# A change to a kernel

A Trainium2 kernel in raw Bass. Each change is traced through the code before it is run; then its result is given, and at the end why.

## The inputs

From the reference program:

~~~python
kernel_name = 'mk_prb_d1_jaxref_r4_f2e13b'
~~~

The reference program's inputs, by name, type and shape:

~~~text
L0_attn_x: float32 [16, 512, 256]
L0_attn_w_qkv: float32 [768, 256]
L0_attn_w_out: float32 [256, 256]
L0_ffn_wqkv: float32 [2, 256, 1536]
L0_ffn_q_scale: float32 [2, 64]
L0_ffn_k_scale: float32 [2, 64]
L0_ffn_wo: float32 [2, 512, 256]
L0_ffn_ln_g: float32 [2, 256]
L0_ffn_ln_b: float32 [2, 256]
L0_ffn_w1: float32 [2, 256, 1364]
L0_ffn_b1: float32 [2, 1364]
L0_ffn_w2: float32 [2, 682, 256]
L0_ffn_b2: float32 [2, 256]
~~~

## The kernel

This version passes the check below. Parts that the changes do not touch are left out, as marked.

~~~python
from contextlib import ExitStack
import numpy as np
import concourse.bass as bass
from concourse import mybir
ALU = mybir.AluOpType
ACT = mybir.ActivationFunctionType
AX = mybir.AxisListType
F32, F16, BF16, I32 = mybir.dt.float32, mybir.dt.float16, mybir.dt.bfloat16, mybir.dt.int32
P = 128
WSCALE = 1024.0
KBOOST = 32.0
EPS = 1e-5
# ... lines 13 to 18 left out
    def up(self, I, n=1):
        self.seen[I.id] = self.seen.get(I.id, 0) + n
        return self.sem, n
    def at(self, I, n):
        return self.sem, I.b * self.per + (n + 1)
# ... lines 24 to 30 left out
class Section:
    def __init__(self, name, steps, loop=None):
        self.name, self.steps, self.loop = name, steps, loop
class PsumPlan:
    def __init__(self, pools, sections, tiles_of, outer, slow):
# ... lines 36 to 38 left out
        for sec in sections:
# ... lines 40 to 42 left out
            last_step = {(step[1].id, key): n for n, step in enumerate(sec.steps["PE"]) for key, _, _ in tiles_of(step)}
            f0, e0 = dict(fills), dict(frees)
            for n, step in enumerate(sec.steps["PE"]):
# ... lines 46 to 59 left out
            rounds = sec.loop[1] - sec.loop[0] if sec.loop else 1
            self.per_loop[sec.name] = {s: (fills[s] - f0[s], frees[s] - e0[s]) for s in slots}
            for s in slots:
                fills[s] = f0[s] + rounds * (fills[s] - f0[s])
                frees[s] = e0[s] + rounds * (frees[s] - e0[s])
        self.per_outer = {s: (fills[s], frees[s]) for s in slots}
ENGINES = ("PE", "ACT", "DVE", "POOL", "SP")
def woven(order, **streams):
    found = {}
    for engine in ENGINES:
        found[engine] = []
        for word in (order if isinstance(order, str) else order[engine]).split():
            stream, step = word.split(".")
            kind, *r = step.split(",")
            if stream in streams:
                found[engine].append((kind, streams[stream], *[int(v) for v in r]))
    return found
def joined(*parts):
    return {engine: [step for part in parts for step in part[engine]] for engine in ENGINES}
# ... lines 79 to 109 left out
class Walk:
    def __init__(self, phase, eng, name, batches_per_outer=0):
        self.ph, self.eng, self.name, self.bpo = phase, eng, name, batches_per_outer
    def run(self, steps, layer=None):
        for sec in self.ph.sections:
            if sec.loop:
                with self.eng.Fori(sec.loop[0], sec.loop[1]) as i:
# ... lines 117 to 131 left out
    def _count(self, s, base, which):
        v = base
        if self.sec.loop:
            v = v + (self.i - self.sec.loop[0]) * self.ph.plan.per_loop[self.sec.name][s][which]
# ... lines 136 to 141 left out
    def is_free(self, *key):
        s, _, frees, _ = self.ph.plan.tile[(self.sec.name, self.I.id) + key]
        return At((self.ph.free[s], self._count(s, frees, 1) + 1), frees)
    def is_drained(self, *key):
        s, _, frees, n_free = self.ph.plan.tile[(self.sec.name, self.I.id) + key]
        return At((self.ph.free[s], self._count(s, frees + n_free, 1) + 1), frees + n_free)
    def wait(self, a, b):
        if a[0] is b[0]:
            self.eng.wait_ge(*max(a, b, key=lambda at: at.count))
        else:
            self.eng.wait_ge(*a)
            self.eng.wait_ge(*b)
# ... lines 154 to 166 left out
def rope_tables(T, Dh):
    half = Dh // 2
    inv = (np.float32(1.0) / np.float32(10000.0) ** (np.arange(half, dtype=np.float32) / np.float32(half))).astype(np.float32)
    ang = (np.arange(T, dtype=np.float32)[None, :] * inv[:, None]).astype(np.float64)
    freq = (np.arange(P) // (P // 2 // half)) % half
# ... lines 172 to 197 left out
def full_attention_phase(nc, counts, x, w_qkv, w_out, out, attn_res):
    B, T, D = x.shape
    NT, NC = T // P, D // P
    H = 16
    DH = D // H
# ... lines 203 to 209 left out
    S = P // 2
# ... lines 211 to 213 left out
    last = B - 1
    order = {
        "PE": """T.M2,3,0,0 B.M1,0,0 B.M1,0,1 T.M2,3,0,1 T.M2,3,1,0 T.M2,3,1,1 T.MV,3,0,0 T.MV,3,0,1 B.M1,1,0 T.MV,3,1,0 T.MV,3,1,1
               T.M2,3,2,0 B.M1,1,1 B.M1,2,0 T.M2,3,2,1 B.M1,2,1 T.MV,3,2,0 T.MV,3,2,1 T.M2,3,3,0 T.M2,3,3,1 B.M1,3,0 T.MV,3,3,0
               B.M1,3,1 B.M1,4,0 A.XT B.M1,4,1 B.MM,0 T.MV,3,3,1 T.MO,3 B.M1,5,0 B.M1,5,1 A.PQ,0 T.MT A.PQ,1 B.M1,6,0 T.MP B.M2,0,0,0
               B.M2,0,0,1 B.M1,6,1 B.MV,0,0,0 B.MV,0,0,1 B.M2,0,1,0 B.M1,7,0 B.M2,0,1,1 B.M1,7,1 B.M2,0,2,0 B.M2,0,2,1 B.MV,0,1,0
               B.MV,0,1,1 B.M1,8,0 B.M2,0,3,0 B.M1,8,1 B.MM,1 B.M1,9,0 A.PV B.M1,9,1 B.M2,0,3,1 B.MV,0,2,0 B.MV,0,2,1 B.M1,10,0
# ... lines 221 to 225 left out
        "ACT": """T.M2,3,0,0 T.M2,3,0,1 T.M2,3,1,0 T.M2,3,1,1 T.MV,3,0,0 T.MV,3,0,1 T.MV,3,1,0 T.MV,3,1,1 T.M2,3,2,0 T.M2,3,2,1
               T.MV,3,2,0 T.MV,3,2,1 T.M2,3,3,0 T.M2,3,3,1 A.XT B.MM,0 T.MV,3,3,0 T.MV,3,3,1 T.MT A.SP,0 B.M2,0,0,0 B.M2,0,0,1
               B.MV,0,0,0 B.MV,0,0,1 B.M2,0,1,0 B.M2,0,1,1 B.M2,0,2,0 B.M2,0,2,1 B.MV,0,1,0 B.MV,0,1,1 B.M2,0,3,0 B.MM,1 A.PV
               B.M2,0,3,1 B.MV,0,2,0 B.MV,0,2,1 B.M2,1,0,0 A.SP,1 B.M2,1,0,1 B.MV,0,3,0 B.MV,0,3,1 B.M2,1,1,0 B.M2,1,1,1 B.MV,1,0,0
# ... lines 230 to 232 left out
        "DVE": """B.M1,0,0 B.M1,0,1 A.LN,0 B.M1,1,0 B.M1,1,1 B.M1,2,0 B.M1,2,1 A.LN,2 B.M1,3,0 B.M1,3,1 B.M1,4,0 A.XT B.M1,4,1 B.M1,5,0
               T.MO,3 B.M1,5,1 A.PQ,0 T.MT A.PQ,1 B.M1,6,0 T.MP B.M1,6,1 B.M1,7,0 B.M1,7,1 B.M1,8,0 B.M1,8,1 B.M1,9,0 B.M1,9,1
               B.M1,10,0 B.M1,10,1 B.M1,11,0 B.M1,11,1 B.MO,0 B.M1,12,0 B.M1,12,1 B.M1,13,0 B.M1,13,1 B.M1,14,0 B.M1,14,1 B.M1,15,0
               B.M1,15,1 B.MO,1 B.MO,2""",
        "POOL": """A.LN,1 A.PQ,0 A.PQ,1 A.SP,0 A.SP,1""",
        "SP": """A.LX T.XR A.LS B.MM,0 A.ST,0 A.ST,1 B.MM,1 A.ST,2 T.MP A.ST,3 A.ST,4 B.MM,2 A.ST,5 A.ST,6 A.ST,7 B.MM,3""",
    }
    def a(name, par, add, first=False):
        return Inst(name, par, add, first)
    sections = [
        Section("start", woven(order, A=a("A_0", 0, lambda i: 0, True))),
        Section("first", joined(woven(order, B=a("B_0", 0, lambda i: 0), A=a("A_1", 1, lambda i: 1)),
                                woven(order, B=a("B_1", 1, lambda i: 1), T=a("T_0", 0, lambda i: 0), A=a("A_2", 0, lambda i: 2)))),
        Section("pairs", joined(woven(order, B=a("B_even", 0, lambda i: i * 2), T=a("T_odd", 1, lambda i: i * 2 - 1),
                                      A=a("A_odd", 1, lambda i: i * 2 + 1)),
                                woven(order, B=a("B_odd", 1, lambda i: i * 2 + 1), T=a("T_even", 0, lambda i: i * 2),
                                      A=a("A_even", 0, lambda i: i * 2 + 2))), loop=(1, B // 2 - 1)),
        Section("end", joined(woven(order, B=a("B_14", 0, lambda i: last - 1), T=a("T_13", 1, lambda i: last - 2),
                                    A=a("A_15", 1, lambda i: last)),
                              woven(order, B=a("B_15", 1, lambda i: last), T=a("T_14", 0, lambda i: last - 1)),
                              woven(order, T=a("T_15", 1, lambda i: last)))),
    ]
    pools = {"pair": ["p0", "p1", "p2"], "acc": ["o0", "o1"]}
    def tiles_of(step):
        kind, I, *r = step
        return {
            "XT": lambda: [(("XT",), "pair", 1)],
            "PQ": lambda: [(("PQ", *r), "pair", 1)],
            "PV": lambda: [(("PV",), "pair", 1)],
# ... lines 262 to 269 left out
    with ExitStack() as ctx:
# ... lines 271 to 275 left out
        wq_h, wq_l = sb("wq_h", [P, NC, 3 * D], F16), sb("wq_l", [P, NC, 3 * D], F16)
        wo_h, wo_l = sb("wo_h", [P, NC, D], F16), sb("wo_l", [P, NC, D], F16)
        cos_t, sin_t = sb("cos", [P, T], F32), sb("sin", [P, 2, T], F32)
        ident, identf = sb("ident", [P, P], F16), sb("identf", [P, P], F32)
        xin, xr = sb("xin", [P, NT, D], F32), sb("xr", [P, NT, D], F32)
        res, xn = sb("res", [P, NT, D], F32), sb("xn", [P, NT, D], F32)
# ... lines 282 to 291 left out
        OT = [sb(f"OT{r}", [P, T], F32) for r in range(2)]
        rden, on = sb("rden", [P, NT * HG], F32), sb("on", [P, NT, D], F32)
        oT_h, oT_l = sb("oT_h", [P, NC, T], F16), sb("oT_l", [P, NC, T], F16)
        mark_r = sb("mark_r", [1, 1], F32)
        mark_v = sb("mark_v", [1, 1], F32)
        stage_q = QT[1][:, :, :].rearrange("p h t -> p (h t)").bitcast(F32)[:, 0:NC * 3 * D].rearrange("p (c n) -> p c n", c=NC)
        stage_o = QT[1][:, :, :].rearrange("p h t -> p (h t)").bitcast(F32)[:, NC * 3 * D:NC * 4 * D].rearrange("p (c n) -> p c n", c=NC)
# ... lines 299 to 318 left out
        def _(pe):
            w = Walk(ph, pe, "PE")
# ... lines 321 to 324 left out
            def xt(I):
                pe.wait_ge(*xn_ready.at(I, NT))
                pe.wait_ge(*w.is_free("XT"))
                for c in range(NC):
                    for t in range(NT):
                        mm = pe.transpose(psum[w.slot("XT")][:, c * T + t * P:c * T + (t + 1) * P],
                                          xn[:, t, c * P:(c + 1) * P], identf[:])
                mm.then_inc(*w.fills("XT"))
            def pq(I, i):
                w.wait(w.is_drained("XT"), w.is_free("PQ", i))
                for half in range(2):
                    n0 = i * D + half * P
                    for c in range(NC):
                        for k, (a_, b_) in enumerate(((wq_h, xT_h), (wq_l, xT_h), (wq_h, xT_l))):
                            mm = pe.matmul(psum[w.slot("PQ", i)][:, half * T:(half + 1) * T], a_[:, c, n0:n0 + P], b_[:, c, :],
                                           start=(c == 0 and k == 0), stop=(c == NC - 1 and k == 2))
                mm.then_inc(*w.fills("PQ", i))
            def pv(I):
                pe.wait_ge(*w.is_free("PV"))
                for t in range(NT):
                    for c in range(NC):
                        for k, (a_, b_) in enumerate(((xT_h, wq_h), (xT_h, wq_l), (xT_l, wq_h))):
                            mm = pe.matmul(psum[w.slot("PV")][:, t * D:(t + 1) * D], a_[:, c, t * P:(t + 1) * P],
                                           b_[:, c, 2 * D:3 * D], start=(c == 0 and k == 0), stop=(c == NC - 1 and k == 2))
                mm.then_inc(*w.fills("PV"))
            def m1(I, h, u):
                if h == u == 0:
                    pe.wait_ge(*stacked.at(I, stacked.per))
                pe.wait_ge(*w.is_free("M1", h, u))
                pr, t = h // 2, 2 * (h % 2) + u
                for e in range(2):
                    mm = pe.matmul(psum[w.slot("M1", h, u)][:, e * T:(e + 1) * T],
                                   QT[I.par][e * S:e * S + KR, pr, t * P:(t + 1) * P], KT[I.par][e * S:e * S + KR, pr, :],
                                   start=True, stop=True)
                mm.then_inc(*w.fills("M1", h, u))
            def mmax(I, g):
                w.wait(w.is_drained("M1", (g + 1) * HG - 1, NT // 2 - 1), w.is_free("MM", g))
# ... lines 362 to 365 left out
            def m2(I, g, kt, u):
                if kt == u == 0:
                    pe.wait_ge(*mrow_done.at(I, 32 * (g + 1)))
                pe.wait_ge(*w.is_free("M2", g, kt, u))
                pr = g * HG // 2 + u
                for e in range(2):
                    rows = slice(e * S, e * S + KR + 1)
# ... lines 373 to 375 left out
            def mv_(I, g, kt, u):
                if kt == u == 0:
                    pe.wait_ge(*w.is_free("MV", g))
                pe.wait_ge(*w.is_drained("M2", g, kt, u))
# ... lines 380 to 386 left out
            def mo(I, g):
                w.wait(w.is_drained("MV", g), w.is_free("MO", g))
                for t in range(NT):
                    mm = pe.transpose(psum[w.slot("MO", g)][:, t * P:(t + 1) * P], OT[g % 2][:, t * P:(t + 1) * P], identf[:])
                mm.then_inc(*w.fills("MO", g))
            def mt(I):
                w.wait(w.is_drained("MO", NG - 1), w.is_free("MT"))
# ... lines 394 to 398 left out
            def mp(I):
                w.wait(w.is_drained("MT"), w.is_free("MP"))
                for t in range(NT):
                    for c in range(NC):
                        for k, (a_, b_) in enumerate(((oT_h, wo_h), (oT_h, wo_l), (oT_l, wo_h))):
                            mm = pe.matmul(psum[w.slot("MP")][:, t * D:(t + 1) * D], a_[:, c, t * P:(t + 1) * P],
                                           b_[:, c, :], start=(c == 0 and k == 0), stop=(c == NC - 1 and k == 2))
                mm.then_inc(*w.fills("MP"))
            w.run({"XT": xt, "PQ": pq, "PV": pv, "M1": m1, "MM": mmax, "M2": m2, "MV": mv_, "MO": mo, "MT": mt, "MP": mp})
        @block.scalar
        def _(act):
            w = Walk(ph, act, "ACT")
            act.wait_ge(w_loaded, 16)
            act.activation(wq_h[:, :, 0:D], stage_q[:, :, 0:D], ACT.Copy, scale=WSCALE * DH ** -0.5).then_inc(w_hi, 1)
            act.activation(wq_h[:, :, D:3 * D], stage_q[:, :, D:3 * D], ACT.Copy, scale=WSCALE).then_inc(w_hi, 1)
# ... lines 414 to 417 left out
            def xt(I):
                act.wait_ge(*w.is_full("XT"))
                act.activation(xT_h[:].rearrange("p c t -> p (c t)"), psum[w.slot("XT")][:, :], ACT.Copy)\
                    .then_inc(*xT_h_ready.up(I))
            def pv(I):
                if I.id not in ("A_0", "A_1"):
                    act.wait_ge(*rden_late.before(I, 2))
                act.wait_ge(*w.is_full("PV"))
                act.activation(vm[I.par][:, :, :, 0:DH], psum[w.slot("PV")][:, :].rearrange("p (t h d) -> p t h d", t=NT, h=H),
                               ACT.Copy, scale=1 / WSCALE).then_inc(*w.frees("PV"))
# ... lines 428 to 447 left out
            def mv_(I, g, kt, u):
# ... lines 449 to 451 left out
                act.activation(OT[g % 2][:], psum[w.slot("MV", g)][:, :], ACT.Copy)\
# ... lines 453 to 457 left out
            w.run({"XT": xt, "PV": pv, "SP": sp_, "MM": mmax, "M2": m2, "MV": mv_, "MT": mt})
        @block.vector
        def _(dve):
            w = Walk(ph, dve, "DVE")
            dve.wait_ge(w_hi, 1)
            dve.scalar_tensor_tensor(wq_l[:, :, 0:D], stage_q[:, :, 0:D], WSCALE * DH ** -0.5, wq_h[:, :, 0:D],
                                     ALU.mult, ALU.subtract).then_inc(w_lo, 1)
            dve.wait_ge(w_hi, 2)
            dve.scalar_tensor_tensor(wq_l[:, :, D:3 * D], stage_q[:, :, D:3 * D], WSCALE, wq_h[:, :, D:3 * D],
# ... lines 467 to 470 left out
            for m in KT:
                for e in range(2):
                    dve.memset(m[e * S + S // 2:(e + 1) * S, :, :], 1.0).then_inc(const_done, 1)
# ... lines 474 to 481 left out
            def ln_statistics(I, link):
# ... lines 483 to 486 left out
                dve.memset(mark_v[:], 0.0)
# ... lines 488 to 497 left out
            def xt(I):
                dve.wait_ge(*xT_h_ready.at(I, 1))
                dve.tensor_tensor(xT_l[:].rearrange("p c t -> p (c t)"), psum[w.slot("XT")][:, :],
                                  xT_h[:].rearrange("p c t -> p (c t)"), ALU.subtract)\
                    .then_inc(*w.frees("XT"))
# ... lines 503 to 537 left out
            w.run({"LN": ln, "XT": xt, "PQ": pq, "M1": m1, "MO": mo, "MT": mt, "MP": mp})
        @block.gpsimd
        def _(pool):
# ... lines 541 to 563 left out
            def pq(I, i):
                pool.wait_ge(*w.is_drained("PQ", i))
# ... lines 566 to 569 left out
            w.run({"LN": ln, "PQ": pq, "SP": sp_})
        @block.sync
        def _(sp):
            hold = lambda at: stop(sp, at, sp_held)
            w = Walk(ph, sp, "SP")
# ... lines 575 to 581 left out
            def stack(I, k):
                i, pair = divmod(k, 4)
                dst, order_ = ((QT, (hi, lo, hi)), (KT, (hi, hi, lo)))[i]
                e, half = divmod(pair, 2)
# ... lines 586 to 588 left out
                for part, src in enumerate(order_):
                    r0 = e * S + part * DH + half * HB
                    sp.dma_start(dst[I.par][r0:r0 + HB, :, :], src[i][e * S:(e + 1) * S, half, :]).then_inc(*stacked.up(I, 16))
# ... lines 592 to 601 left out
            def mmax(I, g):
                hold(w.is_drained("MM", g))
                for e in range(2):
                    sp.dma_start(QT[I.par][e * S + KR:e * S + KR + 1, g * HG // 2:(g + 1) * HG // 2, :],
                                 mT[e * HG // 2:(e + 1) * HG // 2, :]).then_inc(*mrow_done.up(I, 16))
            def mp(I):
                hold(w.is_drained("MP"))
                sp.dma_start(res_v[I.b], res[:]).then_inc(*res_stored.up(I, 16))
            w.run({"LX": lx, "XR": xr_, "LS": ls, "ST": stack, "MM": mmax, "MP": mp})
            end = Inst("after", 0, None)
            end.b = B
            hold(xn_stored.at(end, 0))
            hold(res_stored.at(end, 0))
    return ph.measured()
def layers_phase(nc, counts, wqkv, q_scale, k_scale, wo, ln_g, ln_b, w1, b1, w2, b2, out, attn_res):
    B, T, D = out.shape
    L = wqkv.shape[0]
    NT, NC = T // P, D // P
    W = P
    INNER = wo.shape[1]
    H = 8
    DH = INNER // H
    NP_ = H // 2
    HID = w2.shape[1]
    NF = -(-HID // P)
    TAIL = HID - (NF - 1) * P
    NK = 2 * (NT - 1) * W + W
    G32 = 32
    HALF = P // 2
    base_cos, base_sin = xpos_tables(T, DH, W, 8.0)
    cos_d = nc.inline_tensor(base_cos, name="xpos_cos").ap()
    sin_d = nc.inline_tensor(base_sin, name="xpos_sin").ap()
    last_only = np.zeros((L, 1), np.float32)
# ... lines 635 to 648 stand in the diff
        "SP": """F.W2,0 A.XT N.LX F.W2,1 F.W2,2 C.XR N.XH""",
    }
    a = lambda n, add: Inst(n, 0, add)
    prep = a("prep", lambda i: 0)
    sections = [
# ... lines 654 to 664 stand in the diff
    def tiles_of(step):
        kind, I, *r = step
        return {
            "WB": lambda: [(("WB",), "pair", 1)],
            "XT": lambda: [(("XT",), "pair", 1)],
            "QK": lambda: [(("QK", *r), "pair", 1)],
            "V": lambda: [(("V", *r), "pair", 1)],
            "ST": lambda: [(("STa", *r), "pair", 1), (("STb", *r), "pair", 1)],
            "L1": lambda: [(("L1", 2 * r[0] + e), "pair", 1) for e in range(2)],
            "LM": lambda: [(("LM",), "pair", 1)],
            "L2": lambda: [(("L2", 2 * r[0] + e), "pair", 1) for e in range(2)],
            "PV": lambda: [(("PV", *r), "pair", 1)],
            "OT": lambda: [(("OT", *r), "pair", 1)],
            "WO": lambda: [(("WO",), "pair", 1 if r[0] == 0 else None)],
            "XH": lambda: [(("XH",), "pair", 1)],
            "W1": lambda: [(("W1", *r), "pair", 1)],
            "W2": lambda: [(("W2",), "pair", 1 if r[0] == 0 else None)],
        }.get(kind, lambda: [])()
    with ExitStack() as ctx:
        def sb(name, shape, dt):
            return ctx.enter_context(nc.sbuf_tensor("f_" + name, shape, dt))
        ph = Phase(nc, ctx, "f", counts, pools, sections, tiles_of, outer=L, slow={"QK": 2.5})
        psum = {s: ctx.enter_context(nc.psum_tensor("f_" + s, [P, 1024], F32)) for s in pools["pair"]}
        wq_h, wq_l = sb("wq_h", [P, NC, 3 * INNER], F16), sb("wq_l", [P, NC, 3 * INNER], F16)
        wo_h, wo_l = sb("wo_h", [P, NP_, D], F16), sb("wo_l", [P, NP_, D], F16)
        w1_h, w1_l = sb("w1_h", [P, NC, 2 * HID], F16), sb("w1_l", [P, NC, 2 * HID], F16)
        wt_h, wt_l = [sb(n, [P, NC, HALF + TAIL], F16) for n in ("wt_h", "wt_l")]
        w2_h, w2_l = sb("w2_h", [P, NF, D], F16), sb("w2_l", [P, NF, D], F16)
        cos_t, sin_t = sb("cos", [P, NT, 2, DH], F32), sb("sin", [P, NT, 2, DH], F32)
        qk_scale, lng, lnb = sb("qk_scale", [P, 2, DH], F32), sb("lng", [P, NC], F32), sb("lnb", [P, NC], F32)
        b1_t, bias, b2_t = sb("b1", [P, 2, NF], F32), sb("bias", [P, 2, NF], F32), sb("b2", [P, D], F32)
# ... lines 696 to 698 left out
        xs = sb("xs", [P, NT, D], F32)
# ... lines 700 to 710 left out
        Pall = sb("Ph", [P, 4, 2, NK], F16)
        Pp = [Pall[:, r] for r in range(4)]
        rden, on = sb("rden", [P, NP_, 2, NT], F32), sb("on", [P, NT, INNER], F32)
        oT_h, oT_l = sb("oT_h", [P, NP_, T], F16), sb("oT_l", [P, NP_, T], F16)
        x1, x1s, xb = sb("x1", [P, NT, D], F32), sb("x1s", [P, NT, D // 2], F32), sb("xb", [P, NT, D], F32)
        stats, mv = sb("stats", [P, NT, 2, 6], F32), sb("mv", [P, NT, 2], F32)
        var, rstd, tmp = sb("var", [P, NT], F32), sb("rstd", [P, NT], F32), sb("tmp", [P, NT], F32)
        xh = sb("xh", [P, NT, D], F32)
        xhT_h, xhT_l = sb("xhT_h", [P, NC, T], F16), sb("xhT_l", [P, NC, T], F16)
        G, hp_ = [[sb(f"{n}{r}", [P, T], F32) for r in range(k)] for n, k in (("G", 2), ("hp", 3))]
        hT_h, hT_l = sb("hT_h", [P, NF, T], F16), sb("hT_l", [P, NF, T], F16)
        ar, xr = xh, sb("xr", [P, NT, D], F32)
        mark_v, mark_p = sb("mark_v", [1, 1], F32), sb("mark_p", [1, 1], F32)
        mark_l = sb("mark_l", [1, H], F32)
        mark_x, mark_h = sb("mark_x", [1, 1], F32), sb("mark_h", [1, 1], F32)
        st_q = qkt[:].rearrange("p h t -> p (h t)").bitcast(F32)[:, 0:NC * 3 * INNER].rearrange("p (c n) -> p c n", c=NC)
        st_1 = Pall[:].rearrange("p r e k -> p (r e k)").bitcast(F32)[:, 0:NC * 2 * HID].rearrange("p (c n) -> p c n", c=NC)
        st_2 = hT_h[:].rearrange("p f t -> p (f t)").bitcast(F32).rearrange("p (f n) -> p f n", f=NF)
        st_o = u[0][:].rearrange("p (f n) -> p f n", f=NP_)
        S = ph.new_signal
        wq_loaded, w1_loaded, wo_loaded, tables_loaded = S("wq_loaded"), S("w1_loaded"), S("wo_loaded"), S("tables_loaded")
        w_hi, w_lo, w1_scaled, tables_done = S("w_hi"), S("w_lo"), S("w1_scaled"), S("tables_done")
        x_loaded, xT_h_ready, sq_ready, rn_link = S("x_loaded"), S("xT_h_ready"), S("sq_ready"), S("rn_link")
        bt_used, u_ready, hi_ready, ss_ready, stack_ready = S("bt_used"), S("u_ready"), S("hi_ready"), S("ss_ready"), S("stack_ready")
        rden_ready, oT_h_ready = S("rden_ready"), S("oT_h_ready")
        negm_ready = S("negm_ready")
        rn_ready = S("rn_ready")
        x1_ready, shifted, ar_loaded, xb_ready, z_ready = S("x1_ready"), S("shifted"), S("ar_loaded"), S("xb_ready"), S("z_ready")
        ln_link, xh_ready, xhT_h_ready = S("ln_link"), S("xh_ready"), S("xhT_h_ready")
# ... lines 740 to 745 stand in the diff
        N_CONST, N_MASK = 7, 12
        out_v = out.rearrange("b (t p) d -> b p t d", p=P)
        res_v = attn_res.rearrange("b (t p) d -> b p t d", p=P)
        block = ctx.enter_context(nc.Block())
        def q_hi(r):
            return qst[r][:].rearrange("p h (s d) -> p (h s) d", s=2).rearrange("p (c x) d -> p c x d", x=4)[:, :, 0::3, :]
        def q_lo(r):
            return qst[r][:].rearrange("p h (s d) -> p (h s) d", s=2).rearrange("p (c x) d -> p c x d", x=4)[:, :, 1:3, :]
        def layer_inst(layer):
            I = Inst("layer", 0, None)
            I.b = layer
            return I
        def rows(f):
            return P if f < NF - 1 else TAIL
        def hidden(g, f):
            return slice(g * HID + f * P, g * HID + f * P + rows(f))
        @block.tensor
        def _(pe):
            w = Walk(ph, pe, "PE", B)
            pe.wait_ge(const_done, N_CONST)
            pe.wait_ge(mask_done, N_MASK)
            def weight_bias(I):
                K = layer_inst(w.layer)
                pe.wait_ge(*w1_loaded.at(K, w1_loaded.per))
                pe.wait_ge(*w.is_free("WB"))
                for g in range(2):
                    for f in range(NF):
                        for c in range(NC):
                            mm = pe.matmul(psum[w.slot("WB")][0:rows(f), g * NF + f:g * NF + f + 1],
# ... lines 775 to 778 left out
            def to_columns(key, src, ready):
                pe.wait_ge(*ready)
                pe.wait_ge(*w.is_free(key))
# ... lines 782 to 786 left out
            def xt(I):
                to_columns("XT", xs, x_loaded.at(I, 16))
            def qk(I, t):
                pe.wait_ge(*xT_ready.at(I, 1))
                pe.wait_ge(*w.is_free("QK", t))
                project("QK", t, (0, INNER))
# ... lines 793 to 800 left out
            def v_(I, t):
                pe.wait_ge(*xT_ready.at(I, 1))
                pe.wait_ge(*w.is_free("V", t))
                project("V", t, (2 * INNER,))
            def st(I, t):
                for key, ready, parts in (("STa", q_lo_ready, (qst, khh)), ("STb", stack_ready, (klt,))):
                    pe.wait_ge(*ready.at(I, t + 1))
                    pe.wait_ge(*w.is_free(key, t))
# ... lines 809 to 814 left out
            def l1(I, hp):
                w.wait(w.is_drained("STa", NT - 1), w.is_free("L1", 2 * hp))
                pe.wait_ge(*w.is_free("L1", 2 * hp + 1))
                tiles = [psum[w.slot("L1", 2 * hp + e)] for e in range(2)]
# ... lines 819 to 823 left out
                for n in range(NT):
                    lo = 1 if n == 0 else 0
                    for e, ps in enumerate(tiles):
                        half = slice(e * HALF, (e + 1) * HALF)
                        mm = pe.matmul(ps[:, (2 * n + lo) * W:2 * (n + 1) * W], QT[half, 2 * hp + e, n * W:(n + 1) * W],
                                       KH[half, 2 * hp + e, (n - 1 + lo) * W:(n + 1) * W], start=False, stop=True, skip_group_check=True)
                        if n == NT - 1:
                            mm.then_inc(*w.fills("L1", 2 * hp + e))
            def lm(I):
                pe.wait_ge(*negm_ready.at(I, 1))
                pe.wait_ge(*w.is_free("LM"))
                ps = psum[w.slot("LM")][:, :].bitcast(BF16)
                for t in range(NT):
                    mm = pe.transpose(ps[:, t * P:(t + 1) * P], negm4[:, t].rearrange("p g h -> p (g h)"), identb[:])
                mm.then_inc(*w.fills("LM"))
            def l2(I, hp):
                w.wait(w.is_drained("LM"), w.is_free("L2", 2 * hp))
                pe.wait_ge(*w.is_free("L2", 2 * hp + 1))
                def dst(e, j):
                    return psum[w.slot("L2", 2 * hp + e)][:, 2 * j * W:2 * j * W + min(2 * W, T - j * W)]
                def q(j):
                    return slice(j * W, j * W + min(2 * W, T - j * W))
                for j0 in range(2):
                    for e in range(2):
                        for j in (j0, j0 + 2):
                            g = slice((2 * e + j // 2) * G32, (2 * e + j // 2 + 1) * G32)
                            pe.matmul(dst(e, j), sel[g, 2 * hp + e, :], mT[g, q(j)], start=(j0 == 0), stop=False, skip_group_check=True)
                for e in range(2):
                    h = 2 * hp + e
                    for j in range(NT):
                        pe.matmul(dst(e, j), KH[:, h, j * W:(j + 1) * W], QT[:, h, q(j)], start=False, stop=False, skip_group_check=True)
                for j in range(NT):
                    for e in range(2):
                        half = slice(e * HALF, (e + 1) * HALF)
                        mm = pe.matmul(dst(e, j), KL[half, hp, j * W:(j + 1) * W], QT[half, 2 * hp + e, q(j)], start=False, stop=True,
                                       skip_group_check=True)
                        if j == NT - 1:
                            mm.then_inc(*w.fills("L2", 2 * hp + e))
            def pv(I, hp):
                pe.wait_ge(*p_lo_ready.at(I, 2 * hp + 2))
                pe.wait_ge(*w.is_free("PV", hp))
                for e in range(2):
                    h = 2 * hp + e
                    for t in range(NT):
                        for j in range(max(t - 1, 0), t + 1):
                            at = 2 * j + t - j
                            dst = psum[w.slot("PV", hp)][:, e * T + t * (DH + 1):e * T + (t + 1) * (DH + 1)]
                            p_hi, p_lo = [Pp[h % 4][:, part, at * W:(at + 1) * W] for part in range(2)]
                            pe.matmul(dst, p_hi, vl[:, j, h, 0:DH + 1], start=(t == 0), stop=False, skip_group_check=True)
                            pe.matmul(dst[:, 0:DH], p_hi, vl[:, j, h, DH + 1:], start=False, stop=False, skip_group_check=True)
# ... lines 874 to 880 stand in the diff
                                          on[:, t, c * P:(c + 1) * P], identf[:])
                mm.then_inc(*w.fills("OT", half))
            def to_rows(key, tiles, cs, n_k, parts, w_h, w_l):
                for t in tiles:
                    for c in cs:
                        for k, (a_, b_) in enumerate(((parts[0], w_h), (parts[0], w_l), (parts[1], w_h))):
                            mm = pe.matmul(psum[w.slot(key)][:, t * D:(t + 1) * D], a_[:, c, t * P:(t + 1) * P], b_[:, c, :],
                                           start=(c == 0 and k == 0 and t % 2 == 0), stop=(c == n_k - 1 and k == 2),
                                           skip_group_check=True)
                return mm
            def wo_(I, c):
                pe.wait_ge(*w.is_drained("OT", c // 2))
                if c == 0:
                    pe.wait_ge(*w.is_free("WO"))
                mm = to_rows("WO", range(NT), (c,), NP_, (oT_h, oT_l), wo_h, wo_l)
                if c == NP_ - 1:
                    mm.then_inc(*w.fills("WO"))
            def xh_(I):
                to_columns("XH", xh, xh_ready.at(I, 1))
            def w1_(I, f):
                pe.wait_ge(*xhT_ready.at(I, 1))
                pe.wait_ge(*w.is_free("W1", f))
                if f == NF - 1:
                    for c in range(NC):
                        for k, (a_, b_) in enumerate(((wt_h, xhT_h), (wt_l, xhT_h), (wt_h, xhT_l))):
                            mm = pe.matmul(psum[w.slot("W1", f)][0:HALF + TAIL, 0:T], a_[:, c, :], b_[:, c, :],
                                           start=(c == 0 and k == 0), stop=(c == NC - 1 and k == 2))
                    mm.then_inc(*w.fills("W1", f))
                    return
                for g in range(2):
                    for c in range(NC):
                        for k, (a_, b_) in enumerate(((w1_h, xhT_h), (w1_l, xhT_h), (w1_h, xhT_l))):
                            mm = pe.matmul(psum[w.slot("W1", f)][0:rows(f), g * T:(g + 1) * T], a_[:, c, hidden(g, f)], b_[:, c, :],
                                           start=(c == 0 and k == 0), stop=(c == NC - 1 and k == 2))
                mm.then_inc(*w.fills("W1", f))
            def w2_(I, part):
                if part == 0:
                    pe.wait_ge(*w.is_free("W2"))
                pe.wait_ge(*hl_ready.at(I, NF * (part + 1) // 3))
                mm = to_rows("W2", range(NT), range(NF * part // 3, NF * (part + 1) // 3), NF, (hT_h, hT_l), w2_h, w2_l)
                if part == 2:
                    mm.then_inc(*w.fills("W2"))
            with pe.Fori(0, L) as layer:
                w.run({"WB": weight_bias, "XT": xt, "QK": qk, "V": v_, "ST": st, "L1": l1, "LM": lm, "L2": l2, "PV": pv,
                       "OT": ot, "WO": wo_, "XH": xh_, "W1": w1_, "W2": w2_}, layer)
        @block.scalar
        def _(act):
# ... lines 928 to 943 left out
            def xt(I):
                act.wait_ge(*v_hi_ready.before(I, 1))
                act.wait_ge(*w.is_full("XT"))
                act.activation(xT_h[:, :, 1:T + 1], psum[w.slot("XT")][:, :].rearrange("p (c t) -> p c t", c=NC), ACT.Copy)\
                    .then_inc(*xT_h_ready.up(I))
            def qk(I, t):
                act.wait_ge(*w.is_full("QK", t))
                if t > 0:
                    act.wait_ge(*ss_ready.at(I, t))
                act.activation(sq[:], psum[w.slot("QK", t)][:, :], ACT.Square).then_inc(*sq_ready.up(I))
            def v_(I, t):
                act.wait_ge(*w.is_full("V", t))
                act.activation(vl[:, t, :, 0:DH], psum[w.slot("V", t)][:, 0:INNER].rearrange("p (h d) -> p h d", h=H), ACT.Copy,
# ... lines 957 to 972 left out
            def lm(I):
                act.wait_ge(*w.is_full("LM"))
                act.activation(mT[:], psum[w.slot("LM")][:, :].bitcast(BF16)[:, 0:T], ACT.Copy).then_inc(*w.frees("LM"))
            def l2(I, hp):
                for h in (2 * hp, 2 * hp + 1):
                    act.wait_ge(*w.is_full("L2", h))
                    if h >= 2:
                        act.wait_ge(*p_lo_ready.at(I, h - 1))
                    act.activation(Pl[h % 2][:], psum[w.slot("L2", h)][:, 0:NK], ACT.Exp, scale=1 / KBOOST)\
                        .then_inc(*w.frees("L2", h))
            def p_hi(I, hp):
                if hp >= 2:
                    act.wait_ge(*w.is_full("PV", hp - 2))
                for h in (2 * hp, 2 * hp + 1):
                    act.wait_ge(*masked.at(I, 2 * h + 2))
                    act.activation(Pp[h % 4][:, 0, :], Pl[h % 2][:], ACT.Copy).then_inc(*p_hi_ready.up(I))
            def ot(I, half):
                act.wait_ge(*w.is_full("OT", half))
                act.activation(oT_h[:, 2 * half:2 * half + 2, :].rearrange("p c t -> p (c t)"), psum[w.slot("OT", half)][:, :], ACT.Copy)\
                    .then_inc(*oT_h_ready.up(I))
            def xh_(I):
                act.wait_ge(*w.is_full("XH"))
                act.activation(xhT_h[:].rearrange("p c t -> p (c t)"), psum[w.slot("XH")][:, :], ACT.Copy).then_inc(*xhT_h_ready.up(I))
            def w1_(I, f):
                n = rows(f)
                act.wait_ge(*w.is_full("W1", f))
                gates = psum[w.slot("W1", f)][0:n, T:2 * T] if f < NF - 1 else psum[w.slot("W1", f)][0:n, 0:T]
                act.activation(G[f % 2][0:n, :], gates, ACT.Gelu, bias=bias[0:n, 1, f:f + 1],
                               scale=1 / WSCALE).then_inc(*g_ready.up(I))
            def h1(I, f):
                n = rows(f)
                act.wait_ge(*w.is_drained("W1", f))
# ... lines 1005 to 1007 left out
            with act.Fori(0, L) as layer:
                w.run({"WB": weight_hi, "XT": xt, "QK": qk, "V": v_, "HI": hi, "ST": st, "LM": lm, "L2": l2, "PH": p_hi, "OT": ot,
                       "XH": xh_, "W1": w1_, "H1": h1}, layer)
        @block.vector
        def _(dve):
            w = Walk(ph, dve, "DVE", B)
# ... lines 1014 to 1023 left out
            dve.memset(mark_v[:], 0.0).then_inc(const_done, 1)
            dve.wait_ge(const_done, N_CONST - 2)
            dve.memset(mark_v[:], 0.0).then_inc(const_done, 2)
# ... lines 1027 to 1062 left out
            def xt(I):
                dve.wait_ge(*xT_h_ready.at(I, 1))
                dve.tensor_tensor(xT_l[:, :, 1:T + 1], psum[w.slot("XT")][:, :].rearrange("p (c t) -> p c t", c=NC),
                                  xT_h[:, :, 1:T + 1], ALU.subtract).then_inc(*w.frees("XT"))
                dve.memset(mark_x[:], 0.0).then_inc(*xT_ready.up(I))
            def qk(I, t):
                ps = psum[w.slot("QK", t)]
# ... lines 1070 to 1084 left out
                ins.then_inc(*w.frees("QK", t))
            def v_(I, t):
                dve.wait_ge(*v_hi_ready.at(I, t + 1))
                dve.scalar_tensor_tensor(vl[:, t, :, DH + 1:], psum[w.slot("V", t)][:, 0:INNER].rearrange("p (h d) -> p h d", h=H),
                                         1 / WSCALE, vl[:, t, :, 0:DH], ALU.mult, ALU.subtract).then_inc(*w.frees("V", t))
            def p_lo(I, hp):
                for h in (2 * hp, 2 * hp + 1):
                    dve.wait_ge(*p_hi_ready.at(I, h + 1))
                    dve.tensor_tensor(Pp[h % 4][:, 1, :], Pl[h % 2][:], Pp[h % 4][:, 0, :], ALU.subtract).then_inc(*p_lo_ready.up(I))
            def rn_(I):
                def link(ins):
                    ins.then_inc(*rn_link.up(I))
                    dve.wait_ge(*rn_link.now(I))
                def flat(m):
                    return m[:].rearrange("p t h -> p (t h)")
                dve.wait_ge(*ss_ready.at(I, NT))
                dve.wait_ge(*u_ready.before(I, 1))
                link(dve.tensor_scalar(flat(ss), flat(ss), (NORM_MIN * WSCALE) ** 2, None, ALU.max))
                rsqrt(dve, link, flat(ss), flat(rn), flat(rt))
                dve.memset(mark_v[:], 0.0).then_inc(*rn_ready.up(I))
            def sh(I, t):
                dve.wait_ge(*hi_ready.at(I, t + 1))
                dve.tensor_tensor(klt[t][:].rearrange("p (h d) -> p h d", h=H), u[t][:, INNER:].rearrange("p (h d) -> p h d", h=H),
                                  khh[t][:, :, 0:DH], ALU.subtract).then_inc(*stack_ready.up(I))
            def l1(I, hp):
                for h in (2 * hp, 2 * hp + 1):
                    dve.wait_ge(*w.is_full("L1", h))
                    dve.tensor_reduce(negm[:, :, h], psum[w.slot("L1", h)][:, :].rearrange("p (n k) -> p n k", n=NT),
                                      AX.X, ALU.max, negate=True).then_inc(*w.frees("L1", h))
            def lm(I):
                dve.wait_ge(*w.is_drained("L1", H - 1))
                dve.tensor_copy(negm4[:, :, :, 0:H], negm[:].unsqueeze(2).to_broadcast([P, NT, P // G32, H])).then_inc(*negm_ready.up(I))
            def pv(I, hp):
                dve.wait_ge(*w.is_full("PV", hp))
                ps = psum[w.slot("PV", hp)][:, :].rearrange("p (e r) -> p e r", e=2)[:, :, 0:NT * (DH + 1)]\
                    .rearrange("p e (t d) -> p e t d", t=NT)
                dve.reciprocal(rden[:, hp], ps[:, :, :, DH]).then_inc(*rden_ready.up(I))
# ... lines 1122 to 1127 stand in the diff
                                  oT_h[:, 2 * half:2 * half + 2, :].rearrange("p c t -> p (c t)"), ALU.subtract)\
                    .then_inc(*w.frees("OT", half))
            def wo_(I, c):
                if c < NP_ - 1:
                    return
                dve.wait_ge(*w.is_full("WO"))
                dve.wait_ge(*xr_loaded.at(I, 16))
                dve.wait_ge(*shifted.before(I, 1))
                dve.wait_ge(*xb_ready.before(I, 1))
                dve.scalar_tensor_tensor(x1[:].rearrange("p t d -> p (t d)"), psum[w.slot("WO")][:, :], 1 / WSCALE,
                                         xr[:].rearrange("p t d -> p (t d)"), ALU.mult, ALU.add).then_inc(*w.frees("WO"))
                dve.memset(mark_v[:], 0.0).then_inc(*x1_ready.up(I))
            def zb(I):
                dve.wait_ge(*xb_ready.at(I, 1))
                dve.wait_ge(*ar_loaded.at(I, 16))
                dve.scalar_tensor_tensor(xb[:].rearrange("p t d -> p (t d)"), ar[:].rearrange("p t d -> p (t d)"), is_last[:, 0:1],
                                         xb[:].rearrange("p t d -> p (t d)"), ALU.mult, ALU.add).then_inc(*z_ready.up(I))
            def ln(I):
                def link(ins):
                    ins.then_inc(*ln_link.up(I))
                    dve.wait_ge(*ln_link.now(I))
                dve.wait_ge(*z_ready.before(I, 1))
                dve.wait_ge(*shifted.at(I, 32))
                for t in range(NT):
                    dve.bn_stats(stats[:, t, 0, :], x1[:, t, 0:D // 2])
                    ins = dve.bn_stats(stats[:, t, 1, :], x1s[:, t, :])
                link(ins)
                dve.memset(mark_v[:], 0.0)
                for t in range(NT):
                    ins = dve.bn_aggr(mv[:, t, :], stats[:, t].rearrange("p a s -> p (a s)"))
# ... lines 1158 to 1160 left out
                for t in range(NT):
                    for i, src in enumerate((x1[:, t, 0:D // 2], x1s[:, t, :])):
                        ins = dve.tensor_scalar(xh[:, t, i * (D // 2):(i + 1) * (D // 2)], src, mv[:, t, 0:1], rstd[:, t:t + 1],
                                                ALU.subtract, ALU.mult)
                ins.then_inc(*xh_ready.up(I))
            def xh_(I):
                dve.wait_ge(*xhT_h_ready.at(I, 1))
                dve.tensor_tensor(xhT_l[:].rearrange("p c t -> p (c t)"), psum[w.slot("XH")][:, :],
                                  xhT_h[:].rearrange("p c t -> p (c t)"), ALU.subtract).then_inc(*w.frees("XH"))
                dve.memset(mark_h[:], 0.0).then_inc(*xhT_ready.up(I))
            def w1_(I, f):
# ... lines 1172 to 1176 left out
                dve.scalar_tensor_tensor(hp_[f % 3][0:n, :], psum[w.slot("W1", f)][r0:r0 + n, 0:T], bias[0:n, 0, f:f + 1],
                                         G[f % 2][0:n, :], ALU.add, ALU.mult).then_inc(*w.frees("W1", f))
            def w2_(I, part):
                if part < 2:
                    return
                dve.wait_ge(*w.is_full("W2"))
                dve.wait_ge(*z_ready.at(I, 1))
                dve.scalar_tensor_tensor(xb[:].rearrange("p t d -> p (t d)"), psum[w.slot("W2")][:, :], 1 / WSCALE,
                                         xb[:].rearrange("p t d -> p (t d)"), ALU.mult, ALU.add).then_inc(*w.frees("W2"))
            with dve.Fori(0, L) as layer:
                w.run({"WB": weights, "XT": xt, "QK": qk, "V": v_, "PL": p_lo, "RN": rn_, "SH": sh, "L1": l1, "LM": lm, "PV": pv, "OT": ot, "WO": wo_,
                       "LN": ln, "ZB": zb, "XH": xh_, "W1": w1_, "W2": w2_}, layer)
        @block.gpsimd
        def _(pool):
# ... lines 1191 to 1209 left out
            def qk(I, t):
                pool.wait_ge(*w.is_drained("QK", t))
# ... lines 1212 to 1225 left out
            def l2(I, hp):
                for h in (2 * hp, 2 * hp + 1):
                    pool.wait_ge(*w.is_drained("L2", h))
# ... lines 1229 to 1235 left out
            def ls(I):
                pool.wait_ge(*x1_ready.at(I, 1))
                pool.wait_ge(*y_stored.at(I, 0))
                pool.tensor_tensor(xb[:], x1[:], b2_t[:].unsqueeze(1).to_broadcast([P, NT, D]), ALU.add).then_inc(*xb_ready.up(I))
            with pool.Fori(0, L) as layer:
                w.run({"QK": qk, "NM": nm, "SQ": sq_, "H1": h1, "L2": l2, "LS": ls}, layer)
        @block.sync
        def _(sp):
            hold = lambda at: stop(sp, at, sp_held)
            w = Walk(ph, sp, "SP", B)
# ... lines 1246 to 1279 left out
            def lx(I):
                hold(x1_ready.at(I, 1))
                hold(xh_ready.before(I, 1))
                sp.dma_start(x1s[1:P, :, :], x1[0:P - 1, :, D // 2:D]).then_inc(*shifted.up(I, 16))
                sp.dma_start(x1s[0:1, 1:NT, :], x1[P - 1:P, 0:NT - 1, D // 2:D]).then_inc(*shifted.up(I, 16))
# ... lines 1285 to 1287 left out
            def w2_(I, part):
                if part < 2:
                    return
                hold(w.is_drained("W2"))
                sp.dma_start(out_v[I.local], xb[:]).then_inc(*y_stored.up(I, 16))
            with sp.Fori(0, L) as layer:
                w.run({"WB": weights, "XT": xt, "XR": xr_, "LX": lx, "XH": xh_, "W2": w2_}, layer)
# ... lines 1295 to 1306 left out
    at = np.arange(n).reshape(3, -1)
# ... lines 1308 to 1324 left out
~~~

## The check

Each version is built for the chip and then run in the instruction-level simulator with its race detector on. The run must end, and the outputs must be finite and agree with the reference within bounds. A version can fail by a data race, a semaphore race, a deadlock, NaN or inf, wrong values, a read of memory that it has not written, or a refusal by the build. The simulator fills memory that was never written with NaN and refuses most reads of bytes that still belong to an earlier tile. The race detector takes semaphore waits and drains, with what follows from them, as order. Queue order serves between TensorE's matmuls and transposes, except in the row-tile case below; on another engine it does not order a compute instruction's write after an earlier compute instruction's read, whatever the distance. It also counts as data races, when nothing orders them, two engines on one PSUM bank and 32-partition quadrant, reads included; two matmuls from different row tiles of one tiling mode into one bank and quadrant; and two Pool instructions in which different Q7 cores both read or both write the same 16 partitions, the cores being counted from each operand's start partition. A wait on an engine's compute instruction covers its earlier compute instructions. Most reads of SBUF or PSUM bytes last written under another tensor's name are refused, padding included.

## Change 1, to the kernel above

~~~diff
--- before.py
+++ after.py
@@ -635,14 +635,12 @@
     last_only[L - 1] = 1.0
     last_only_d = nc.inline_tensor(last_only, name="last_only").ap()
     order = {
-        "PE": """C.V,0 C.V,1 C.V,2 C.V,3 A.XT C.ST,0 A.QK,0 C.ST,1 A.QK,1 C.ST,2 A.QK,2 C.ST,3 A.QK,3 F.W1,0 F.W1,1 C.L1,0 C.L1,1
-               F.W1,2 C.L1,2 C.L1,3 F.W1,3 F.W1,4 F.W1,5 C.LM F.W2,0 C.L2,0 F.W2,1 F.W2,2 C.L2,1 C.PV,0 C.L2,2 C.L2,3 C.PV,1 C.PV,2
-               C.OT,0 C.PV,3 N.XH C.OT,1 C.WO,0 C.WO,1 C.WO,2 C.WO,3""",
-        "ACT": """C.V,0 C.V,1 C.V,2 C.V,3 A.XT C.ST,0 A.QK,0 C.ST,1 A.QK,1 C.ST,2 A.QK,2 C.ST,3 A.QK,3 F.W1,0 F.W1,1 F.H1,0 F.W1,2
-               F.H1,1 F.W1,3 F.H1,2 F.W1,4 F.H1,3 F.W1,5 C.LM F.H1,4 F.H1,5 A.HI,0 C.L2,0 C.PH,0 C.L2,1 C.PH,1 C.L2,2 C.PH,2 C.L2,3 C.PH,3 C.OT,0 A.HI,1 N.XH
-               C.OT,1 A.HI,2 A.HI,3""",
-        "DVE": """C.V,0 C.V,1 C.V,2 C.V,3 A.XT A.QK,0 A.QK,1 A.QK,2 A.QK,3 F.W1,0 F.W1,1 C.L1,0 C.L1,1 F.W1,2 C.L1,2 C.L1,3 C.LM A.RN F.W1,3 F.W1,4 F.W1,5
-               F.W2,0 C.PL,0 N.LN F.W2,1 F.W2,2 C.PL,1 A.SH,0 C.PV,0 C.PL,2 C.PL,3 C.PV,1 C.PV,2 C.OT,0 C.PV,3 N.XH C.OT,1 C.WO,0 C.WO,1 C.WO,2 C.WO,3 A.SH,1
+        "PE": """C.V,0 C.V,1 C.V,2 C.V,3 D.OT,0 A.XT D.OT,1 C.ST,0 A.QK,0 C.ST,1 A.QK,1 C.ST,2 A.QK,2 C.ST,3 A.QK,3 D.WO,0 D.WO,1 D.WO,2 D.WO,3 F.W1,0 F.W1,1 C.L1,0 C.L1,1
+               F.W1,2 C.L1,2 C.L1,3 F.W1,3 F.W1,4 F.W1,5 C.LM F.W2,0 C.L2,0 F.W2,1 F.W2,2 C.L2,1 C.PV,0 C.L2,2 C.L2,3 C.PV,1 C.PV,2 C.PV,3 N.XH""",
+        "ACT": """C.V,0 C.V,1 C.V,2 C.V,3 D.OT,0 A.XT D.OT,1 C.ST,0 A.QK,0 C.ST,1 A.QK,1 C.ST,2 A.QK,2 C.ST,3 A.QK,3 F.W1,0 F.W1,1 F.H1,0 F.W1,2
+               F.H1,1 F.W1,3 F.H1,2 F.W1,4 F.H1,3 F.W1,5 C.LM F.H1,4 F.H1,5 A.HI,0 C.L2,0 C.PH,0 C.L2,1 C.PH,1 C.L2,2 C.PH,2 C.L2,3 C.PH,3 A.HI,1 N.XH A.HI,2 A.HI,3""",
+        "DVE": """C.V,0 C.V,1 C.V,2 C.V,3 D.OT,0 A.XT D.OT,1 A.QK,0 A.QK,1 A.QK,2 A.QK,3 D.WO,0 D.WO,1 D.WO,2 D.WO,3 F.W1,0 F.W1,1 C.L1,0 C.L1,1 F.W1,2 C.L1,2 C.L1,3 C.LM A.RN F.W1,3 F.W1,4 F.W1,5
+               F.W2,0 C.PL,0 N.LN F.W2,1 F.W2,2 C.PL,1 A.SH,0 C.PV,0 C.PL,2 C.PL,3 C.PV,1 C.PV,2 C.PV,3 N.XH A.SH,1
                A.SH,2 N.ZB A.SH,3""",
         "POOL": """A.QK,0 A.QK,1 A.QK,2 A.QK,3 F.H1,0 F.H1,1 F.H1,2 A.NM,0 F.H1,3 F.H1,4 F.H1,5 A.SQ,0 C.L2,0 C.L2,1 A.NM,1 C.L2,2 C.L2,3
                N.LS A.SQ,1 A.NM,2 A.SQ,2 A.NM,3 A.SQ,3""",
@@ -654,11 +652,11 @@
         Section("weights", {engine: [("WB", prep)] for engine in ENGINES}),
         Section("first", woven(order, A=a("A_first", lambda i: 0))),
         Section("second", woven(order, A=a("A_second", lambda i: 1), C=a("C_second", lambda i: 0))),
-        Section("third", woven(order, A=a("A_third", lambda i: 2), C=a("C_third", lambda i: 1), N=a("N_third", lambda i: 0))),
-        Section("rounds", woven(order, A=a("A", lambda i: i), C=a("C", lambda i: i - 1), N=a("N", lambda i: i - 2),
-                                F=a("F", lambda i: i - 3)), loop=(3, B)),
-        Section("last", joined(woven(order, C=a("C_last", lambda i: B - 1), N=a("N_late", lambda i: B - 2), F=a("F_later", lambda i: B - 3)),
-                               woven(order, N=a("N_last", lambda i: B - 1), F=a("F_late", lambda i: B - 2)),
+        Section("third", woven(order, A=a("A_third", lambda i: 2), C=a("C_third", lambda i: 1), D=a("D_third", lambda i: 0), N=a("N_third", lambda i: 0))),
+        Section("rounds", woven(order, A=a("A", lambda i: i), C=a("C", lambda i: i - 1), D=a("D", lambda i: i - 2),
+                                N=a("N", lambda i: i - 2), F=a("F", lambda i: i - 3)), loop=(3, B)),
+        Section("last", joined(woven(order, C=a("C_last", lambda i: B - 1), D=a("D_late", lambda i: B - 2), N=a("N_late", lambda i: B - 2), F=a("F_later", lambda i: B - 3)),
+                               woven(order, D=a("D_last", lambda i: B - 1), N=a("N_last", lambda i: B - 1), F=a("F_late", lambda i: B - 2)),
                                woven(order, F=a("F_last", lambda i: B - 1)))),
     ]
     pools = {"pair": ["p0", "p1", "p2", "p3"]}
@@ -740,6 +738,7 @@
         g_ready, hh_ready, hl_ready, y_stored = S("g_ready"), S("hh_ready"), S("hl_ready"), S("y_stored")
         q_lo_ready, hs_ready, masked = S("q_lo_ready"), S("hs_ready"), S("masked")
         p_hi_ready, p_lo_ready, v_hi_ready = S("p_hi_ready"), S("p_lo_ready"), S("v_hi_ready")
+        on_ready = S("on_ready")
         xT_ready, xhT_ready, xr_loaded = S("xT_ready"), S("xhT_ready"), S("xr_loaded")
         sp_held = ctx.enter_context(nc.semaphore("f_sp_held"))
         const_done, mask_zero, mask_done = [ctx.enter_context(nc.semaphore("f_" + n)) for n in ("const_done", "mask_zero", "mask_done")]
@@ -874,7 +873,8 @@
                             mm = pe.matmul(dst, p_lo, vl[:, j, h, 0:DH + 1], start=False, stop=(j == t), skip_group_check=True)
                 mm.then_inc(*w.fills("PV", hp))
             def ot(I, half):
-                w.wait(w.is_drained("PV", 2 * half + 1), w.is_free("OT", half))
+                pe.wait_ge(*on_ready.at(I, half + 1))
+                pe.wait_ge(*w.is_free("OT", half))
                 for c in (2 * half, 2 * half + 1):
                     for t in range(NT):
                         mm = pe.transpose(psum[w.slot("OT", half)][:, (c % 2) * T + t * P:(c % 2) * T + (t + 1) * P],
@@ -1122,6 +1122,9 @@
                 dve.wait_ge(*rden_ready.now(I))
                 dve.tensor_tensor(on[:, :, hp * P:(hp + 1) * P].rearrange("p t (e d) -> p e t d", e=2), ps[:, :, :, 0:DH],
                                   rden[:, hp].unsqueeze(3).to_broadcast([P, 2, NT, DH]), ALU.mult).then_inc(*w.frees("PV", hp))
+                if hp % 2:
+                    dve.wait_ge(*w.is_drained("PV", hp))
+                    dve.memset(mark_v[:], 0.0).then_inc(*on_ready.up(I))
             def ot(I, half):
                 dve.wait_ge(*oT_h_ready.at(I, half + 1))
                 dve.tensor_tensor(oT_l[:, 2 * half:2 * half + 2, :].rearrange("p c t -> p (c t)"), psum[w.slot("OT", half)][:, :],
~~~

### Trace

1. The hunks.
 - `order`: C.OT and C.WO become D.OT and D.WO on PE, ACT and DVE. OT,0 and OT,1 go around A.XT, and WO goes after A.QK,3 and before F.W1,0. The POOL and SP lists stay.
 - Sections: D is batch i-2, with `D_third` 0, rounds i-2, `D_late` B-2, `D_last` B-1.
 - New signal `on_ready`.
 - PE `ot`: `is_drained("PV", 2*half+1)` becomes `on_ready.at(I, half + 1)`.
 - DVE `pv`: for odd hp, a wait on its own drain, then a `mark_v` memset that raises `on_ready`.
 Buffers touched: on, oT_h, oT_l, xr, x1, mark_v and the slots p0..p3.

2. Batch coverage. C does 0 (second), 1 (third), 2..B-2 (rounds 3..B-1), B-1 (last). D does 0 (third), 1..B-3, B-2, B-1. Each batch has one C and, one woven block later, one D. N has the same batch as D in every block, and in the third part of "last" only F remains. No batch is skipped.

3. Keys. Would any printed wait look up a tile under the wrong instance? OT and WO tiles are now filed under the D ids. PE `wo_` uses `is_drained("OT", c // 2)`, and ACT `ot`, DVE `ot` and DVE `wo_` all run under the D instance. The new DVE wait `is_drained("PV", hp)` runs under C, where PV is still filed. The body of SP's `xr_` is left out, so whether it names a WO tile cannot be seen.

4. `on_ready` counts. Each C instance runs PV,0..3 and raises it at hp 1 and hp 3, so two per batch under every id. `at(I, 1)` and `at(I, 2)` then mean PV,1 and PV,3 of that batch. OT,0 transposes columns c=0,1, which PV,0 and PV,1 write as `hp * P:(hp + 1) * P`; OT,1 takes c=2,3. The memset follows `wait_ge(is_drained("PV", hp))`, the completion of the multiply that wrote `on`, which also covers the earlier PV. Data are complete when PE passes. Both increments of each batch come from DVE in order, so no other increment can meet the wait.

5. `on` is a single buffer living across a round. In round i=5, PE reads batch 3 at D.OT and DVE writes batch 4 at C.PV,0. Can the write overtake the read? DVE passes D.OT,0 and D.OT,1 first, each on `oT_h_ready.at(I, half + 1)`. ACT raises that after `is_full("OT", half)`, which is the transposes' completion. Both reads are therefore over before C.PV,0. In "second" there is no D, but there batch 0 is the first to be written; an earlier layer's `D_last` was waited for by DVE in the same way.

6. oT_h and oT_l. WO of batch 3 reads them in round 5; ACT overwrites oT_h in round 6 after `is_full("OT", 0)`. Those transposes come after WO on PE, whose matmuls complete in program order, as the Trainium skill's TensorE page states. DVE's read of oT_h for the subtraction precedes too, because WO waited for that drain. DVE writes oT_l after `oT_h_ready`, which inherits the same order.

7. xr, where SP still loads in C while the reader is in D. Round 4 loads batch 3; round 5 DVE `wo_` for batch 3 waits `xr_loaded.at(I, 16)`. Round 5 also loads batch 4 into the same bytes. Can that land before the read? SP's order is `F.W2,0 A.XT N.LX F.W2,1 F.W2,2 C.XR`, and N.LX does `hold(x1_ready.at(I, 1))` for batch 3. `x1_ready` is raised by a memset following the x1 instruction on DVE, and a wait on an engine's compute instruction covers its earlier compute instructions. So the load follows the read whatever `xr_` holds on. In "third", N.LX(0) precedes C.XR(1); in the first part of "last", N.LX(B-2) precedes C.XR(B-1).

8. Does SP's hold for a same-round `x1_ready` stop the cycle? Before D.WO, DVE needs V, OT, XT and QK. A.XT stands ahead of N.LX on SP, and xr came last round. `wo_` also waits `shifted.before` and `xb_ready.before`, batch i-3, done by SP and POOL in round i-1. POOL's LS in round i-1 needs the store of batch i-4, which SP issues that round after DVE's F.W2. The dependencies point backwards only. LN, ZB and LS come after D.WO on their own lists.

9. x1 overwritten in round i after LN's reads of batch i-3. DVE's N.XH in round i-1 waits `xhT_h_ready`, which follows `xh_ready` through PE and ACT, so the reads are covered. LX's DMA and POOL's LS are covered by the two `before` waits.

10. Waits that left the end of the C block. ACT's C.OT had shown PV,3 over before the next PH,0 writes Pp[0]. Now ACT has N.XH, whose tile PE fills after C.PV,3; in "second", without N, the next C.V's `is_full` follows it. The vl rewrite by `v_` likewise sits behind `is_full("V", t)`.

11. mark_v. The PV,1 memset is followed in PV,2 by `rden_ready.now(I)`, DVE's own later completion, which covers it. The PV,3 memset is covered when D.OT's `oT_h_ready` arrives, since PE waited on `on_ready`. The LN memset before PV,1 lies ahead of PV,0's rden wait. The memset in `wo_` precedes RN's linked waits.

12. Slots. The plan rebuilds from the PE list. OT and WO occupy one slot each, WO open only across four adjacent steps, and ACT and DVE drain in the same relative order as PE fills: V, OT,0, XT, OT,1, ST/QK, WO, W1. A free wait finds its drainer ahead. The allocator's lines are left out. WO's start flags and row tiles are untouched.

13. Layer turn. ACT may rewrite wo_h only after W1 of F_late and F_last, whose matmuls stand after D_last's WO on PE; DVE itself waited for WO. The weight loaders' lines are left out.

14. Weighing. No fault was found. The riskiest access is xr being reloaded in C while D still reads it, closed by `hold(x1_ready.at(I, 1))` in `lx`. What remains is in unseen lines, chiefly `xr_` and the slot plan. The forecast is a pass.

Verdict before the run: it passes the check (chance of passing: 85 in 100).

### Result

The version passed the check.

## Why change 1 passed

A near version deadlocked:

~~~text
DeadlockException: Deadlock detected!
simulate(): machine quiescent with 42 timeline(s) still parked — deadlock:
  core 0 I-12721: parked on SemWait { wait: SyncWait { sync_type: semaphore, id: 166, ant_name: Some("f_rn_ready"), wait_mode: sem_ge_reg, wait_value: None, wait_reg: Some("Pool_tmp_12718") }, receive_overhead_ns: 35 }
  core 0 I-13301: parked on SemWait { wait: SyncWait { sync_type: semaphore, id: 167, ant_name: Some("f_x1_ready"), wait_mode: sem_ge_reg, wait_value: None, wait_reg: Some("SP_tmp_13290") }, receive_overhead_ns: 0 }
[cut]
~~~

From that version to this one:

~~~diff
--- before.py
+++ after.py
@@ -645,5 +645,5 @@
         "POOL": """A.QK,0 A.QK,1 A.QK,2 A.QK,3 F.H1,0 F.H1,1 F.H1,2 A.NM,0 F.H1,3 F.H1,4 F.H1,5 A.SQ,0 C.L2,0 C.L2,1 A.NM,1 C.L2,2 C.L2,3
                N.LS A.SQ,1 A.NM,2 A.SQ,2 A.NM,3 A.SQ,3""",
-        "SP": """F.W2,0 A.XT N.LX F.W2,1 F.W2,2 D.XR N.XH""",
+        "SP": """F.W2,0 A.XT N.LX F.W2,1 F.W2,2 C.XR N.XH""",
     }
     a = lambda n, add: Inst(n, 0, add)
~~~

The easiest place to break was the `xr` load, whose reader `wo_` moved from C to D while SP's list stayed `F.W2,0 A.XT N.LX F.W2,1 F.W2,2 C.XR N.XH`. In round i, C is batch i-1, D and N are both batch i-2. `C.XR` therefore loads batch i-2 in round i-1, so in round i DVE's `dve.wait_ge(*xr_loaded.at(I, 16))` can be met before SP reaches `hold(x1_ready.at(I, 1))` in `N.LX`.

The near version has `D.XR` in that place. SP then holds in `N.LX` on `x1_ready` of batch i-2. That signal comes from DVE's `wo_`, which waits for an `xr` load of the same batch that stands behind `N.LX` on SP: a cycle. The message fits. The wait through `SP_tmp_13290` is on `f_x1_ready`. The wait through `Pool_tmp_12718` is on `f_rn_ready`, which DVE raises in `A.RN`, after `D.WO` in its list. The parked DVE wait is not printed, so that leg is likely, read from the code. The first such block would be "third".

The rule comes from the code: each engine works through its list in order. Early loading is safe because the same `hold` keeps the next load behind the `x1` instruction that read `xr`.

On a chip. No chip run of this version is shown, and a pass in the simulator leaves that open.

The trace in hindsight. One clause is false, without effect on the verdict: step 8 puts LS after D.WO on its own list, but POOL's list has no WO, and LS follows it through `pool.wait_ge(*x1_ready.at(I, 1))`. Step 8 decided it: it asked whether SP's same-round `x1_ready` hold stops the cycle and closed it with "xr came last round", the very point the near version breaks. Step 7 recounts correctly: round 4 loads batch 3 and round 5 reads it. It closed the opposite danger, an early overwrite, and step 14 ranked that one riskiest, while the near run shows the late load to be the live one. Steps 3, 12 and 13 rested partly on left-out lines: `xr_`, the slot plan and the weight loaders. The pass settles for the simulator that none of them broke this version.

To carry over. When a consumer moves to a later pipeline stream, check for each producer left on another engine's list whether its load is issued before that list waits on the consumer's result, and whether the next load still waits for the moved read.
